# A change to a kernel

A Trainium2 kernel in Tile. Each change is traced through the code before it is run; then its result is given, and at the end why.

## The inputs

The reference program's inputs, by name, type and shape:

~~~text
x: float32 [32, 128, 2048]
cond_128: float32 [32, 128]
fside_S_0: float32 [128]
L0_cond_W0: float32 [128, 128]
L0_cond_b0: float32 [128]
L0_cond_W1: float32 [128, 128]
L0_cond_b1: float32 [128]
L0_cond_W2: float32 [128, 8]
L0_cond_b2: float32 [8]
L0_cond_weight: float32 [8, 128, 128, 1]
L0_cond_bias_k: float32 [8, 128]
L0_ffn_W: float32 [2048, 2048]
L0_ffn_bias: float32 [2048]
L0_ffn_A: float32 [16, 16, 2048]
L0_ffn_Bf: float32 [16, 2048, 16]
L0_ffn_coeffs: float32 [16]
L0_ffn_scales: float32 [16]
L1_cond_weight: float32 [128, 32, 9]
L1_cond_c_weight: float32 [128, 128]
L1_ffn_up: float32 [16, 128, 512]
L1_ffn_down: float32 [16, 512, 128]
L1_ffn_perm: int32 [2048]
~~~

## The kernel

This version passes the check below. Parts that the changes do not touch are left out, as marked.

~~~python
from contextlib import ExitStack
import concourse.bass as bass
import concourse.tile as tile
from concourse import mybir
from concourse.masks import make_identity
from concourse._compat import with_exitstack
FP = mybir.dt.float32
I32 = mybir.dt.int32
AF = mybir.ActivationFunctionType
ALU = mybir.AluOpType
AX = mybir.AxisListType
PSUM = bass.MemoryType.PSUM
DRAM = bass.MemoryType.DRAM
P = 128
B = 32
L = 2048
QW = 512
KEXP = 8
GR = 4
GC = 32
TAPS = 9
NPH = 4
NK = 4
NM = QW // NK
NQ = QW // 2
NCH = L // P
NH = 16
MC = 4
GB = 4
NG = B // GB
GT = GB * P
SLOTS = 24
SMALLS = (
    ("cond", B), ("W0", P), ("b0", 1), ("W1", P), ("b1", 1), ("W2", KEXP), ("b2", KEXP),
    ("bias_k", KEXP), ("cw", GR * P), ("fside", GR),
)
ROUNDS = ("P1", "P2", "P6", "P7", "P5", "P3", "P4")
THIRD = ("P2", "P6", "P7", "P5", "P3")
SKIP = (("P6", 3),)
@with_exitstack
def adaln_ffn_kernel(
    ctx: ExitStack,
    tc: tile.TileContext,
    x: bass.AP,
    xT: bass.AP,
    smalls: bass.AP,
    mixT: bass.AP,
    WT: bass.AP,
    fbias: bass.AP,
    A: bass.AP,
    BfT: bass.AP,
    coeffs: bass.AP,
    toep: bass.AP,
    ffw: bass.AP,
    perm: bass.AP,
    out: bass.AP,
):
    nc = tc.nc
    dram = ctx.enter_context(tc.tile_pool(name="dram", bufs=1, space=DRAM))
    const = ctx.enter_context(tc.tile_pool(name="const", bufs=1))
    agp = ctx.enter_context(tc.tile_pool(name="agp", bufs=2))
    big = ctx.enter_context(tc.tile_pool(name="big", bufs=SLOTS))
    psum = ctx.enter_context(tc.tile_pool(name="psum", bufs=1, space=PSUM))
    banks = [psum.tile([P, QW], FP, name=f"bank{i}", tag=f"bank{i}") for i in range(8)]
    def slot(name, shape=(P, L)):
        return big.tile(list(shape), FP, name=name, tag="s")
    def bank():
        return banks.pop(0)
    def done(*ps):
        banks.extend(ps)
    def halves(t):
        return [t[:, r * NQ : (r + 1) * NQ] for r in range(2)]
    def scratch(name, shape=(P, L)):
        return dram.tile(list(shape), FP, name=name, tag=name)
# ... lines 75 to 91 left out
    ident = const.tile([B, B], FP, name="ident", tag="ident")
    make_identity(nc, ident)
    mix = const.tile([P, KEXP, P], FP, name="mix", tag="mix")
    att_bc = const.tile([P, B * KEXP], FP, name="att_bc", tag="att_bc")
    aggb = const.tile([P, B], FP, name="aggb", tag="aggb")
    ctxb = const.tile([P, GR, B], FP, name="ctxb", tag="ctxb")
    ctx34 = const.tile([P, GR, B], FP, name="ctx34", tag="ctx34")
    pos = const.tile([P, NH], I32, name="pos", tag="pos")
    row = const.tile([P, NH], I32, name="row", tag="row")
    orow = const.tile([P, NG, NH], I32, name="orow", tag="orow")
    wsc = const.tile([P, 2], FP, name="wsc", tag="wsc")
    cs = const.tile([P, 4], FP, name="cs", tag="cs")
    a_sb = [slot(f"a_sb{h}", (P, 2, 2, 4, P)) for h in range(2)]
    bf_sb = [slot(f"bf_sb{h}", (P, 2, 2, QW)) for h in range(2)]
    def a_load(h, k0, k1):
        for ki in range(2):
            i0 = (2 * h + ki) * QW
            nc.sync.dma_start(
                a_sb[h][:, :, ki, k0:k1].rearrange("p c k i -> p c (k i)"),
                A[:, :, i0 + k0 * P : i0 + k1 * P],
            )
    def a_scale(h, k0, k1):
        for c in range(2):
            cols = a_sb[h][:, c, :, k0:k1]
            nc.vector.tensor_scalar(cols, cols, wsc[:, c : c + 1], None, ALU.mult)
    def b_load(h, q, o0=0, n=QW):
        i0 = (2 * h + q) * QW + o0
        nc.sync.dma_start(bf_sb[h][:, :, q, o0 : o0 + n], BfT[:, :, i0 : i0 + n])
    def warm_up():
        t = slot("warm", (P, QW))
        nc.vector.memset(t, 0.0)
        pw = bank()
        for _ in range(2):
            nc.tensor.matmul(pw, lhsT=t[:, 0:P], rhs=t, start=True, stop=True)
        done(pw)
    wsum = slot("wsum", (P, 2, 2, QW))
    def w_load(kh, oh, kc):
        t = slot(f"w_{kh}{oh}{kc}", (P, 2, 2, QW))
        nc.sync.dma_start(t.rearrange("p k o c -> p (k o c)"), WT[kh, oh, kc])
        return t
    def w_store(k, t):
        nc.gpsimd.dma_start(wb_d[k], t.rearrange("p k o c -> p (k o c)"))
    def w_make(k, t, between=lambda: None):
        kh, oh, kc = k
        for oi in range(2):
            for ki in range(2):
                pw = bank()
                n = QW // 2 if k == (0, 0, 0) and oi == 0 else QW
                for o0 in range(0, QW, n):
                    for c in range(2):
                        nc.tensor.matmul(
                            pw[:, o0 : o0 + n], lhsT=a_sb[kh][:, c, ki, kc],
                            rhs=bf_sb[oh][:, c, oi, o0 : o0 + n], start=(c == 0), stop=(c == 1),
                        )
                nc.vector.tensor_tensor(t[:, ki, oi], pw, t[:, ki, oi], ALU.add)
                done(pw)
                between()
        w_store(k, t)
    def a_combine(kh, tt):
        s = slot(f"sa_{kh}", (P, 4, 4, P))
        x11, x12, x21, x22 = (a_sb[kh][:, c, ki] for ki in range(2) for c in range(2))
        tt(s[:, 0], x21, x22, ALU.add)
        tt(s[:, 1], s[:, 0], x11, ALU.subtract)
        tt(s[:, 2], x11, x21, ALU.subtract)
        tt(s[:, 3], x12, s[:, 1], ALU.subtract)
        return {
            "P1": x11, "P2": x12, "P3": s[:, 3], "P4": x22,
            "P5": s[:, 0], "P6": s[:, 1], "P7": s[:, 2],
        }
    def b_combine(oh, tt):
# ... lines 162 to 165 left out
        ]
        def part():
            if parts:
                tt(*parts.pop(0), ALU.subtract)
        return part, {
            "P1": b11, "P2": b21, "P3": b22, "P4": t[:, 3],
            "P5": t[:, 0], "P6": t[:, 1], "P7": t[:, 2],
        }
    def w_make_two(ks, ts, sa, tb):
        pxs, pys, pzs = ([bank() for _ in ks] for _ in range(3))
        def product(n, ps, first, last, ki, oi):
            for (_, _, kc), p, t in zip(ks, ps, ts):
                nc.tensor.matmul(
                    p, lhsT=sa[n][:, kc], rhs=tb[n], start=first, stop=last, skip_group_check=True
                )
                nc.vector.tensor_tensor(t[:, ki, oi], p, t[:, ki, oi], ALU.add)
        product("P1", pxs, True, False, 0, 0)
        product("P2", pzs, True, True, 0, 0)
        done(*pzs)
        product("P6", pxs, False, False, 0, 1)
        product("P5", pys, True, False, 1, 1)
        product("P7", pxs, False, False, 1, 1)
        product("P3", pys, False, True, 0, 1)
        done(*pys)
        product("P4", pxs, False, True, 1, 0)
        done(*pxs)
        for k, t in zip(ks, ts):
            w_store(k, t)
    def row_sums(oh, t):
        for ki in range(2):
            nc.vector.tensor_tensor(wsum[:, oh], wsum[:, oh], t[:, ki], ALU.add)
    def inner_weights(name, ts, between=lambda kc: None):
        t1, t2, t4 = (slot(f"{name}_t{k}", (P, 4, QW)) for k in (1, 2, 4))
        tt = nc.gpsimd.tensor_tensor
        for kc, t in enumerate(ts):
            between(kc)
            b11, b12, b21, b22 = (t[:, ki, oi] for ki in range(2) for oi in range(2))
            tt(t1[:, kc], b12, b11, ALU.subtract)
            tt(t2[:, kc], b22, t1[:, kc], ALU.subtract)
            tt(t4[:, kc], b21, t2[:, kc], ALU.subtract)
        for t in ts:
            tt(t[:, 0, 1], t[:, 1, 1], t[:, 0, 1], ALU.subtract)
        return {
            "t4": t4,
            "P1": [t[:, 0, 0] for t in ts], "P2": [t[:, 1, 0] for t in ts],
            "P3": [t[:, 1, 1] for t in ts], "P7": [t[:, 0, 1] for t in ts],
            "P4": [t4[:, kc] for kc in range(4)], "P5": [t1[:, kc] for kc in range(4)],
            "P6": [t2[:, kc] for kc in range(4)],
        }
    def x_load(g, tp, kh):
        t = slot(f"xt_{g}{tp}{kh}", (P, 2, 2, QW))
        nc.sync.dma_start(t.rearrange("p k s c -> p (k s c)"), xT[g, tp, kh])
        return t
    def part_load(n, g, shape=(P, 2, 2, QW)):
        t = slot(f"{n}_{g}", shape)
        nc.sync.dma_start(t.rearrange("p k s c -> p (k s c)"), part_d[n, g])
        return t
    def part_store(n, g, t, eng=nc.gpsimd):
        eng.dma_start(part_d[n, g], t.rearrange("p k s c -> p (k s c)"))
    def pieces(out, a, b, op):
        for i in range(2):
            for j in range(2):
                nc.gpsimd.tensor_tensor(out[:, i, j], a[:, i, j], b[:, i, j], op)
    def x_loads(r, g):
        return {
            "P1": lambda: [x_load(g, 0, 0)],
            "P2": lambda: [x_load(g, 0, 1)],
            "P6": lambda: [x_load(g, 1, 0), x_load(g, 1, 1), x_load(g, 0, 0)],
            "P7": lambda: [part_load("s3", g)] if 1 < g < 6 else [x_load(g, 0, 0), x_load(g, 1, 0)],
            "P5": lambda: [part_load("s1", g)],
            "P4": lambda: [x_load(g, 1, 1)],
            "P3": lambda: [x_load(g, 0, 1), part_load("s2", g)],
        }[r]()
    def x_combine(r, g, ts):
        a = ts[0]
        tt = nc.gpsimd.tensor_tensor
        if r == "P6":
            b, c, a = ts
            pieces(b, b, c, ALU.add)
            part_store("s1", g, b)
            pieces(a, b, a, ALU.subtract)
            part_store("s2", g, a)
        elif len(ts) > 1:
            pieces(a, a, ts[1], ALU.subtract)
        xa[steps.index((r, g))] = a
        s = slot(f"s_{r}{g}", (P, 4, QW))
        a11, a12, a21, a22 = a[:, 0, 0], a[:, 1, 0], a[:, 0, 1], a[:, 1, 1]
        tt(s[:, 0], a21, a22, ALU.add)
        tt(s[:, 1], s[:, 0], a11, ALU.subtract)
        tt(s[:, 2], a11, a21, ALU.subtract)
        tt(s[:, 3], a12, s[:, 1], ALU.subtract)
        return {
            "P1": a11, "P2": a12, "P3": s[:, 3], "P4": a22,
            "P5": s[:, 0], "P6": s[:, 1], "P7": s[:, 2],
        }
    xa = {}
    SUMS = {
        "P1": (None, ("c00", "c01"), None),
        "P2": (None, ("c00",), ALU.add),
        "P6": (None, ("c01",), ALU.add),
        "P7": ("c01", ("c11", "c10"), None),
        "P5": (None, ("c01", "c11"), ALU.add),
        "P3": (None, ("c01",), ALU.add),
        "P4": ("c10", ("c10",), None),
    }
    def sum_store(r, g, acc):
        for n in SUMS[r][1]:
            if SUMS[r][2]:
                nc.gpsimd.dma_start(
                    part_d[n, g], acc.rearrange("p k s c -> p (k s c)"), accum_op=SUMS[r][2]
                )
            else:
                part_store(n, g, acc, nc.sync)
    def put(acc, fresh, si, oi, ps):
        to = acc[:, si, oi]
        if (si, oi) in fresh:
            nc.vector.tensor_tensor(to, ps, to, ALU.add)
        else:
            nc.scalar.copy(to, ps)
            fresh.update([(si, oi), (si, oi, 0), (si, oi, 1)])
    def begin(r, g, old):
        if old is not None:
            return old, {(si, oi, *h) for si in range(2) for oi in range(2) for h in ((), (0,), (1,))}
        return slot(f"m_{r}{g}", (P, 2, 2, QW)), set()
    def multiply(r, g, lhs, rhs, acc, between):
        px, py, pz = bank(), bank(), bank()
        acc, fresh = acc
        def add(si, oi, ps):
            put(acc, fresh, si, oi, ps)
        def product(k, ps, first, last):
            for kc in range(4):
                nc.tensor.matmul(
                    ps, lhsT=lhs[k][:, bass.ts(kc, P)], rhs=rhs[k][kc],
                    start=first and kc == 0, stop=last and kc == 3, skip_group_check=True,
                )
        product("P1", px, True, False)
        add(0, 0, px)
        between(0)
        product("P2", pz, True, True)
        add(0, 0, pz)
        done(pz)
        between(1)
        product("P6", px, False, False)
        add(0, 1, px)
        between(2)
        product("P5", py, True, False)
        add(1, 1, py)
        between(3)
        product("P7", px, False, False)
        add(1, 1, px)
        between(4)
        product("P3", py, False, True)
        add(0, 1, py)
        done(py)
        between(5)
        product("P4", px, False, True)
        add(1, 0, px)
        done(px)
        stores.append((r, g, acc))
    def third_weights(name, rhs):
        ops, quarters = [], []
        for i, k in enumerate(("P2", "P4")):
            t = slot(f"{name}_q{i}", (P, 4, 2, NQ))
            q = {"P1": [], "P2": [], "P3": [], "P4": [], "P5": [], "P6": [], "P7": []}
            for kc in range(2):
                (r11, r12), (r21, r22) = (halves(rhs[k][2 * h + kc]) for h in range(2))
                for n, r in zip(q, (r11, r21, r22, t[:, 3, kc], t[:, 0, kc], t[:, 1, kc], t[:, 2, kc])):
                    q[n].append(r)
                if i == 0:
                    tt = nc.gpsimd.tensor_tensor
                    tt(t[:, 0, kc], r12, r11, ALU.subtract)
                    tt(t[:, 1, kc], r22, t[:, 0, kc], ALU.subtract)
                    tt(t[:, 2, kc], r22, r12, ALU.subtract)
                    tt(t[:, 3, kc], r21, t[:, 1, kc], ALU.subtract)
            quarters.append(q)
        (r11, r12), (r21, r22) = (
            [rhs["t4"][:, 2 * h : 2 * h + 2, n * NQ : (n + 1) * NQ] for n in range(2)]
            for h in range(2)
        )
        ops = [
            (t[:, 0], r12, r11), (t[:, 1], r22, t[:, 0]), (t[:, 2], r22, r12), (t[:, 3], r21, t[:, 1])
        ]
        return quarters, ops
    def in_pair(r, g):
        return r in THIRD and (r, g // 2) not in SKIP
    def third_inputs(i, eng):
        (x11, x12), (x21, x22) = (
            [xa[n][:, 1, :, h * NQ : (h + 1) * NQ] for h in range(2)] for n in (i, i + 1)
        )
        tt = eng.tensor_tensor
        t = slot(f"sq_{i}", (P, 4, 2, NQ))
        tt(t[:, 0], x21, x22, ALU.add)
        tt(t[:, 1], t[:, 0], x11, ALU.subtract)
        tt(t[:, 2], x11, x21, ALU.subtract)
        tt(t[:, 3], x12, t[:, 1], ALU.subtract)
        return {
            "P1": x11, "P2": x12, "P3": t[:, 3], "P4": x22,
            "P5": t[:, 0], "P6": t[:, 1], "P7": t[:, 2],
        }
    def multiply_third(r, g, lhs, rhs, acc, between, quarters, sq):
        px, py = bank(), bank()
        acc, fresh = acc
        if sq:
            qx, qy, qz = bank(), bank(), bank()
            both = [held.pop(), (acc, fresh)]
        def add(si, oi, ps):
            put(acc, fresh, si, oi, ps)
        def product(k, ps, first, last):
            for kc in range(4):
                nc.tensor.matmul(
                    ps, lhsT=lhs[k][:, bass.ts(kc, P)], rhs=rhs[k][kc],
                    start=first and kc == 0, stop=last and kc == 3, skip_group_check=True,
                )
        def quarter(k, ps, first, last, *to):
            if not sq:
                return
            for i, out in enumerate(halves(ps)):
                for kc in range(2):
                    nc.tensor.matmul(
                        out, lhsT=sq[k][:, i, bass.ts(kc, P)], rhs=quarters[i][k][kc],
                        start=first and i == 0 and kc == 0, stop=last and i == 1 and kc == 1,
                        skip_group_check=True,
                    )
            for b, h in to:
                acc, fresh = both[b]
                part = acc[:, :, 0, h * NQ : (h + 1) * NQ]
                new = [si for si in range(2) if (si, 0, h) not in fresh]
                if not new:
                    nc.vector.tensor_tensor(
                        part, ps.rearrange("p (s n) -> p s n", s=2), part, ALU.add
                    )
                    continue
                for si, p in enumerate(halves(ps)):
                    if si in new:
                        nc.scalar.copy(part[:, si], p)
                        fresh.add((si, 0, h))
                    else:
                        nc.vector.tensor_tensor(part[:, si], p, part[:, si], ALU.add)
                if {(1, 0, 0), (1, 0, 1)} <= fresh:
                    fresh.add((1, 0))
        product("P1", px, True, False)
        add(0, 0, px)
        between(0)
        quarter("P1", qx if sq else None, True, False, (0, 0))
        quarter("P2", qz if sq else None, True, True, (0, 0))
        if sq:
            done(qz)
        product("P5", py, True, False)
        add(1, 1, py)
        between(1)
        quarter("P6", qx if sq else None, False, False, (0, 1))
        quarter("P5", qy if sq else None, True, False, (1, 1))
        product("P6", px, False, False)
        add(0, 1, px)
        between(2)
        quarter("P7", qx if sq else None, False, False, (1, 1))
        quarter("P3", qy if sq else None, False, True, (0, 1))
        if sq:
            done(qy)
        product("P3", py, False, True)
        add(0, 1, py)
        done(py)
        between(3)
        quarter("P4", qx if sq else None, False, True, (1, 0))
        if sq:
            done(qx)
        product("P7", px, False, True)
        add(1, 1, px)
        add(1, 0, px)
        done(px)
        between(4)
        between(5)
        if not sq:
            held.append((acc, fresh))
            return
        for b, (acc, _) in enumerate(both):
            stores.append((r, g - 1 + b, acc))
    held, stores = [], []
    def outer_weights(r, kc):
        def get(d):
            t = slot(f"wo_{r}{kc}", (P, 2, 2, QW))
            nc.sync.dma_start(t.rearrange("p k o c -> p (k o c)"), d)
            return t
        def w(kh, oh):
            return wb_d[kh, oh, kc]
        srcs = {
            "P6": [w(1, 1), w(0, 1), w(0, 0)],
            "P7": [t3_d[kc]],
            "P5": [w(0, 1), w(0, 0)],
            "P4": [w(1, 0), t2_d[kc]],
            "P3": [w(1, 1)],
        }[r]
        ts = [get(d) for d in srcs]
        def combine():
            def keep(d, t):
                nc.gpsimd.dma_start(d[kc], t.rearrange("p k o c -> p (k o c)"))
            if len(ts) > 1:
                pieces(ts[0], ts[0], ts[1], ALU.subtract)
            if len(ts) > 2:
                keep(t3_d, ts[0])
                pieces(ts[2], ts[0], ts[2], ALU.add)
                keep(t2_d, ts[2])
            return ts[-1 if len(ts) > 2 else 0]
        return combine
    ags = {}
    late, ins, pms, xgs, x1ts, va, vb, hts, open_ = {}, {}, {}, {}, {}, {}, {}, {}, {}
    def mixed_kernel(b, ks):
        if ks[0] == 0:
            ags[b] = agp.tile([P, P], FP, name=f"ags_{b}", tag="ag")
        ag = ags[b]
        for k in ks:
            att = att_bc[:, b * KEXP + k : b * KEXP + k + 1]
            if k == 0:
                nc.vector.tensor_scalar(ag, mix[:, 0], att, None, ALU.mult)
            else:
                nc.vector.scalar_tensor_tensor(ag, mix[:, k], att, ag, ALU.mult, ALU.add)
        if ks[-1] == KEXP - 1:
            nc.scalar.dma_start(ag_d[b // NCH][:, bass.ts(b % NCH, P)], ags.pop(b))
    def mix_loads(b):
        g, tp, s = b // GB, b % GB // 2, b % 2
        ag = agp.tile([P, P], FP, name=f"agl_{b}", tag="ag")
        nc.sync.dma_start(ag, ag_d[b // NCH][:, bass.ts(b % NCH, P)])
        u = slot(f"u_{b}", (P, NPH, QW))
        for oh in range(2):
# ... lines 490 to 496 left out
    def mix_bias(b):
        xt = ins[b][1]
        for f in range(NPH):
            nc.gpsimd.tensor_tensor(xt[:, f], xt[:, f], late["fb"][:, f], ALU.add)
    def mix_begin(b):
        pms[b] = [bank() for f in range(NPH)]
        for f, pm in enumerate(pms[b]):
            nc.scalar.mul(pm, late["w1"][:, f], aggb[:, b : b + 1])
    def mix_work(b):
        u, xt, ag = ins.pop(b)
        c, j = divmod(b, 2)
        if j == 0:
            xgs[c] = [slot(f"xg_{c}_{i}", (P, 2, 2, QW)) for i in range(2)]
        for f, pm in enumerate(pms.pop(b)):
            nc.tensor.matmul(
                pm, lhsT=ag, rhs=u[:, f], start=False, stop=True, skip_group_check=True
            )
            nc.vector.tensor_tensor(xt[:, f], pm, xt[:, f], ALU.add)
            done(pm)
            for i in range(2):
                nc.sync.dma_start(
                    xgs[c][i][f * GC : (f + 1) * GC, :, j], xt[i * 2 * GC : (i + 1) * 2 * GC, f]
                )
    def store(c, o, h, t):
        g, j = c // 2, c % 2
        nc.sync.dma_start(
            hx_d[g][:, o, j * 2 * P : (j + 1) * 2 * P].rearrange(
                "(p h s) t -> p h s t", h=2, s=2 * NM // GC
            )[:, h],
            t.rearrange("p k s j r c -> p (k s) (j r c)"),
        )
    def rows_tile(name):
        return slot(name, (P, 2, NM // GC, 2, GR, GC))
    def rows(t, k, i, v):
        for r in range(2):
            nc.vector.transpose(
                t[:, k, :, :, 2 * i + r].rearrange("p s j c -> p j s c"),
                v[:, r].rearrange("p j (s c) -> p j s c", c=GC),
            )
    def residual_rows(c, j, h):
# ... lines 537 to 546 left out
        if j == 1:
            store(c, 1, h, x1ts.pop((c, h)))
    def conv_inputs(c, i, part):
        xg = xgs[c][i].rearrange("p r j n -> p (r j) n")
        d = [xg[:, :, k * NM : (k + 1) * NM] for k in range(NK)]
        tt, stt = nc.vector.tensor_tensor, nc.vector.scalar_tensor_tensor
        low, high = xg[:, :, 0 : 2 * NM], xg[:, :, 2 * NM : 4 * NM]
        if i == 0 and part == 0:
            vb[c] = slot(f"vb_{c}", (P, 2, 2, 4 * NM))
        if part < 2:
            if part == 0:
                va[c, i] = slot(f"va_{c}{i}", (P, 4, 4 * NM))
            v = [va[c, i][:, q].rearrange("p (r m) -> p r m", r=4) for q in range(4)]
# ... lines 560 to 565 left out
            (o0, e0), (o1, e1) = ((t[:, :, 0:NM], t[:, :, NM : 2 * NM]) for t in oes)
            if part == 0:
                stt(oes[0], low, -4.0, high, ALU.mult, ALU.add)
                tt(v[0], e0, o0, ALU.add)
                tt(oes[1], high, low, ALU.subtract)
                stt(v[2], o1, 2.0, e1, ALU.mult, ALU.add)
            else:
                tt(v[1], e0, o0, ALU.subtract)
                stt(v[3], o1, -2.0, e1, ALU.mult, ALU.add)
        else:
            v0, v5 = (vb[c][:, i, q].rearrange("p (r m) -> p r m", r=4) for q in range(2))
            stt(v0, d[1], -5.0, d[3], ALU.mult, ALU.add)
# ... lines 578 to 580 left out
            stt(w5, d[0][:, :, 1:NM], 0.25, w5, ALU.mult, ALU.add)
    def conv_product(ps, k, i, v, first, last):
        for r, (out, rhs) in enumerate(zip(halves(ps), halves(v))):
            w = late["tw"][:, k - 1] if 1 <= k <= 4 else late["te"][:, k // 5]
            nc.tensor.matmul(
                out, lhsT=w[:, 2 * i + r], rhs=rhs,
                start=first and r == 0, stop=last and r == 1, skip_group_check=True,
            )
    def biased(out, ps, c, i, bias, scale):
        for r in range(2):
            for j in range(2):
                part = slice((2 * r + j) * NM, (2 * r + j + 1) * NM)
                b = 2 * c + j
                nc.scalar.activation(
                    out[:, part], ps[:, part], AF.Identity,
                    bias=bias[:, 2 * i + r, b : b + 1], scale=scale,
                )
    def conv_tile(c, i, name):
        return agp.tile([P, QW], FP, name=f"{name}_{c}{i}", tag=name, bufs=1)
    def conv_begin(c, i):
        px, py = bank(), bank()
        v = va[c, i]
        conv_product(px, 1, i, v[:, 0], True, False)
        conv_product(py, 3, i, v[:, 2], True, False)
        q, s = conv_tile(c, i, "cq"), conv_tile(c, i, "cs")
        biased(q, px, c, i, ctxb, 2.0)
        nc.scalar.mul(s, py, 2.0)
        open_[c, i] = px, py, q, s
    def conv_middle(c, i):
        px, py, q, s = open_[c, i]
        v = va[c, i]
        conv_product(px, 2, i, v[:, 1], False, False)
        conv_product(py, 4, i, v[:, 3], False, True)
        r = conv_tile(c, i, "cr")
        biased(r, py, c, i, ctxb, 2.0)
        nc.vector.tensor_tensor(q, q, px, ALU.subtract)
        nc.vector.tensor_tensor(s, s, py, ALU.subtract)
        nc.vector.tensor_tensor(v[:, 2], px, r, ALU.add)
        done(py)
        open_[c, i] = px, q, s, r
    def conv_end(c, i):
        px, q, s, r = open_.pop((c, i))
        y = va[c, i]
        pd = bank()
        conv_product(pd, 5, i, vb[c][:, i, 1], True, True)
        conv_product(px, 0, i, vb[c][:, i, 0], False, True)
        stt = nc.vector.scalar_tensor_tensor
        nc.vector.tensor_tensor(y[:, 1], q, s, ALU.add)
        stt(q, s, 4.0, q, ALU.mult, ALU.add)
        nc.vector.tensor_tensor(y[:, 3], pd, q, ALU.add)
        biased(y[:, 0], px, c, i, ctx34, 1.0)
        done(pd, px)
        stt(y[:, 0], r, 0.25, y[:, 0], ALU.mult, ALU.add)
    def conv_rows(c, i):
        if i == 0:
            hts[c] = [rows_tile(f"ht_{c}{h}") for h in range(2)]
        y = va.pop((c, i))
        for k in (1, 2, 3, 0):
            rows(hts[c][k // 2], k % 2, i, y[:, k].rearrange("p (r j m) -> p r j m", r=2, j=2))
        if i == 1:
            for h, t in enumerate(hts.pop(c)):
                store(c, 0, h, t)
    def stage(k, f):
        for c in range(B // 2):
            n = k - (8 * c - 21)
            if -2 <= n <= 9:
                f(c, n)
    def stage_first(c, n):
        if n in (-2, 1):
            mix_loads(2 * c + (n == 1))
        if n in (-1, 2):
            mix_bias(2 * c + (n == 2))
    def stage_second(c, n):
        if n in (6, 9):
            conv_middle(c, int(n == 9))
        if n in (5, 8):
            conv_inputs(c, int(n == 8), 1)
        if n in (0, 2):
            mix_begin(2 * c + n // 2)
    def stage_third(k):
        stage(k, third_products)
        stage(k, third_rest)
    def third_products(c, n):
        if n in (5, 8):
            conv_begin(c, int(n == 8))
        if n in (6, 9):
            conv_end(c, int(n == 9))
        if n in (0, 2):
            mix_work(2 * c + n // 2)
    def third_rest(c, n):
        if n in (6, 9):
            conv_rows(c, int(n == 9))
        if n == 3:
            residual_rows(c, 0, 0)
            residual_rows(c, 0, 1)
        if n in (4, 5, 7, 8):
            conv_inputs(c, int(n > 5), 2 * (n in (5, 8)))
        if n in (4, 5):
            residual_rows(c, 1, n - 4)
        if n == 8:
            xgs.pop(c)
    ws = []
    t_ring, gl_ring = [], []
    def rings():
        for i in range(3):
            t = slot(f"t_{i}", (P, 2, 2, GT))
            t_ring.extend(t[:, j] for j in range(2))
        for i in range(2):
            t = slot(f"gl_{i}", (P, MC, GT))
            gl_ring.extend(t[:, m] for m in range(MC))
    def gather(g, h, t):
        nc.gpsimd.indirect_dma_start(
            out=t.rearrange("p k t -> p (k t)"), out_offset=None,
            in_=hx_d[g].rearrange("l k t -> l (k t)"),
            in_offset=bass.IndirectOffsetOnAxis(ap=row[:, h : h + 1], axis=0),
        )
    def gather_two(k):
        for i in range(2):
            ts[k + i] = t_ring.pop(0)
            gather(*heads[k + i], ts[k + i])
    def ffn_up(g, h, t):
        gl = [gl_ring.pop(0) for m in range(MC)]
        w = ws[h // 2][:, h % 2]
        for m in range(MC):
            pu = bank()
            nc.tensor.matmul(
                pu, lhsT=w[:, m * P : (m + 1) * P], rhs=t[:, 0], start=True, stop=True
            )
            nc.scalar.activation(gl[m], pu, AF.Gelu)
            done(pu)
        return gl
    def ffn_down(g, h, gl, t):
        pd = bank()
        w = ws[h // 2][:, h % 2]
        for m in range(MC):
            nc.tensor.matmul(
                pd, lhsT=w[:, (MC + m) * P : (MC + m + 1) * P], rhs=gl[m],
                start=(m == 0), stop=(m == MC - 1),
            )
        gl_ring.extend(gl)
        nc.vector.tensor_tensor(t[:, 1], pd, t[:, 1], ALU.add)
        done(pd)
        nc.gpsimd.indirect_dma_start(
            out=out, out_offset=bass.IndirectOffsetOnAxis(ap=orow[:, g, h : h + 1], axis=0),
            in_=t[:, 1], in_offset=None,
        )
        t_ring.append(t)
    def pair(k):
        t = slot(f"ws{k}", (P, 2, 8 * P))
        nc.sync.dma_start(t.rearrange("p h w -> p (h w)"), ffw[k])
        ws.append(t)
    def late_loads():
        late["tw"] = slot("tw_l", (P, 4, GR, P))
        nc.sync.dma_start(late["tw"].rearrange("p k r c -> p (k r c)"), tw_d)
        late["w1"] = slot("w1", (P, NPH, QW))
        nc.sync.dma_start(late["w1"].rearrange("p f n -> p (f n)"), w1_d.to_broadcast([P, L]))
        late["fb"] = slot("fb", (P, NPH, QW))
        nc.sync.dma_start(
            late["fb"].rearrange("p f n -> p (f n)"), fbias.to_broadcast([P, L])
        )
    def small():
        sm = slot("small")
        used = [0]
        def take(rows, cols):
            used[0] += cols
            return sm[0:rows, used[0] - cols : used[0]]
        cond_s, w0, b0s, w1, b1s, w2, b2s, bk, cw, fb = (take(P, n) for _, n in SMALLS)
        nc.scalar.dma_start(sm[:, 0 : used[0]], smalls)
# ... lines 749 to 756 left out
        yield
        p0 = bank()
        nc.tensor.matmul(p0[:, :B], lhsT=w0, rhs=cond_s, start=True, stop=True)
        nc.scalar.activation(h0, p0[:, :B], AF.Gelu, bias=b0s)
        done(p0)
        yield
        p1 = bank()
        nc.tensor.matmul(p1[:, :B], lhsT=w1, rhs=h0, start=True, stop=True)
        nc.scalar.activation(h1, p1[:, :B], AF.Gelu, bias=b1s)
        done(p1)
        yield
        p2 = bank()
        nc.tensor.matmul(p2[:B, :KEXP], lhsT=h1, rhs=w2, start=True, stop=True)
        nc.vector.tensor_tensor(lg, p2[:B, :KEXP], b2s[0:B], ALU.add)
        done(p2)
        nc.vector.tensor_reduce(mx, lg, AX.X, ALU.max)
        nc.vector.tensor_scalar(lg, lg, mx, None, ALU.subtract)
        nc.scalar.activation(ex, lg, AF.Exp)
        nc.vector.tensor_reduce(su, ex, AX.X, ALU.add)
# ... lines 776 to 783 left out
        yield
        p3 = bank()
        nc.tensor.matmul(p3[:, : B * KEXP], lhsT=ones[0:B], rhs=adiag, start=True, stop=True)
        nc.vector.tensor_copy(att_bc, p3[:, : B * KEXP])
        done(p3)
        ab = att_bc.rearrange("p (b k) -> p b k", k=KEXP)
        nc.vector.tensor_scalar(aggb, ab[:, :, 0], bk[:, 0:1], None, ALU.mult)
# ... lines 791 to 794 left out
        for r in range(GR):
            p4 = bank()
            nc.tensor.matmul(
                p4[:, :B], lhsT=cw[:, r * P : (r + 1) * P], rhs=cond_s, start=True, stop=True
            )
            nc.vector.tensor_scalar(ctxb[:, r], p4[:, :B], fb[:, r : r + 1], None, ALU.add)
            done(p4)
        nc.vector.tensor_scalar(ctx34, ctxb, 0.75, None, ALU.mult)
        nc.vector.tensor_scalar(row, pos, 3, 9, ALU.bitwise_and, ALU.logical_shift_left)
# ... lines 804 to 816 left out
        col, line = take(GC, 4 * 16), take(GC, 4 * 16)
# ... lines 818 to 861 left out
        (kh, oh, kc) for kh, oh in ((0, 0), (0, 1), (1, 1), (1, 0)) for kc in range(4)
    ]
    steps = [(r, g) for r in ROUNDS for g in range(NG)]
    warm_up()
    nc.sync.dma_start(cs, coeffs)
# ... lines 867 to 882 left out
    nc.gpsimd.memset(wsum, 0.0)
    lhs, sa, tb = {}, {}, {}
    sa[0] = a_combine(0, nc.gpsimd.tensor_tensor)
    first = [wt.pop(k) for k in blocks[0:4]]
    part, tb[1] = b_combine(1, nc.vector.tensor_tensor)
    def make_first(kc):
        t = first[kc]
        if kc == 3:
            w_make(blocks[kc], t, part)
        else:
            w_make(blocks[kc], t)
        made.append(blocks[kc])
        if kc == 2:
            lhs[0] = x_combine(*steps[0], xs.pop(0))
        nc.gpsimd.tensor_tensor(wsum[:, 0, 1], wsum[:, 0, 1], t[:, 0, 1], ALU.add)
    rhs = inner_weights("P1", first, make_first)
    a_load(1, 0, 4)
    unsummed, unsummed_first = [], list(first)
    olds, sums = {}, {}
    chain = small()
    nxt, waiting, ts = {}, {}, {}
    heads = [(g, h) for g in range(NG) for h in range(NH)]
    def olds_load(i):
        r, g = steps[i]
        olds[i] = SUMS[r][0] and part_load(SUMS[r][0], g)
    def store_sums():
        for what in stores:
            sum_store(*what)
        stores.clear()
    def sum_begin(i):
        sums[i] = begin(*steps[i], olds.pop(i))
    for i, (r, g) in enumerate(steps):
        ri = i // NG
        last_round = ri + 1 == len(ROUNDS)
        if i == 0:
            olds_load(0)
        sum_begin(i)
        if i + 1 < len(steps):
            if i + 1 not in xs:
                xs[i + 1] = x_loads(*steps[i + 1])
            if not last_round:
                lhs[i + 1] = x_combine(*steps[i + 1], xs.pop(i + 1))
                if r in THIRD and g == 0:
                    quarters, quarter_ops = third_weights(r, rhs)
                if in_pair(r, g) and g % 2 == 0 and g > 0 and r != "P6":
                    sq = third_inputs(i, nc.gpsimd)
        if i + 1 < len(steps) and not last_round:
            olds_load(i + 1)
        ahead = i + 2 < len(steps) and ri > 0 and not last_round
        if ahead and steps[i + 2][0] != "P6":
            xs[i + 2] = x_loads(*steps[i + 2])
        store_sums()
        if g == NG - (1 if ri else 2) and ri < len(ROUNDS) - 1:
            nxt = inner_weights(ROUNDS[ri + 1], [nxt[kc] for kc in range(4)])
        if ri == 0:
            ks = blocks[4 + 2 * g : 6 + 2 * g]
            if ks:
                two = [wt.pop(k) for k in ks]
                w_make_two(ks, two, sa[ks[0][0]], tb[ks[0][1]])
                made.extend(ks)
                if g == 1:
                    a_scale(1, 0, 4)
                    sa[1] = a_combine(1, nc.gpsimd.tensor_tensor)
                if g == 3:
                    part, tb[0] = b_combine(0, nc.gpsimd.tensor_tensor)
                    for _ in range(4):
                        part()
                for k, t in zip(ks, two):
                    unsummed.append((k[1], t))
                    if k[:2] == (1, 0):
                        nxt[k[2]] = t
        elif ri + 1 < len(ROUNDS):
            for k, combine in waiting.items():
                nxt[k] = combine()
            waiting = {}
            if 2 <= g < 6:
                waiting[g - 2] = outer_weights(ROUNDS[ri + 1], g - 2)
        if last_round and g == 0:
            late_loads()
        if last_round and g == 2:
            late["te"] = mix.rearrange("p (k r) c -> p k r c", k=2)
            nc.sync.dma_start(mix.rearrange("p k c -> p (k c)"), te_d)
        k0 = 3 * (g - NG)
        if last_round:
            stage(k0, stage_first)
        def between(j):
            b = (ri - 1) * (NG - 2) + g + 1 if ri > 0 else g - (NG - 2)
            if (g in range(1, NG - 1) if ri > 0 else g >= NG - 2) and b < B and j < KEXP // 2:
                mixed_kernel(b, (2 * j, 2 * j + 1))
            if ri == 0 and j == 2:
                for k in blocks[6 + 2 * g : 8 + 2 * g]:
                    wt[k] = w_load(*k)
            if r in THIRD and j < 4 and quarter_ops:
                nc.vector.tensor_tensor(*quarter_ops.pop(0), ALU.subtract)
            if j == 3 and ahead and steps[i + 2][0] == "P6":
                xs[i + 2] = x_loads(*steps[i + 2])
            if ri == 0 and j in (1, 3) and unsummed:
                row_sums(*unsummed.pop())
            if ri == 0 and j == 5 and unsummed_first:
                t = unsummed_first.pop(0)
                tt = nc.vector.tensor_tensor
                tt(wsum[:, 0, 0], wsum[:, 0, 0], t[:, 0, 0], ALU.add)
                tt(wsum[:, 0], wsum[:, 0], t[:, 1], ALU.add)
            if last_round:
                if j == 3 and i + 1 < len(steps):
                    lhs[i + 1] = x_combine(*steps[i + 1], xs.pop(i + 1))
                    olds_load(i + 1)
                if j in (2, 4):
                    stage(k0 + j // 2, stage_first)
                if j % 2:
                    stage_third(k0 + j // 2)
                else:
                    stage(k0 + j // 2, stage_second)
        if ri == 0 and 1 < g < 6:
            other = x_load(g, 1, 0)
        if in_pair(r, g):
            multiply_third(
                r, g, lhs.pop(i), rhs, sums.pop(i), between, quarters, sq if g % 2 else None
            )
        else:
            multiply(r, g, lhs.pop(i), rhs, sums.pop(i), between)
        if ri == 0 and 1 < g < 6:
            pieces(other, xa[i], other, ALU.subtract)
            part_store("s3", g, other)
        xa.pop(i - 1, None)
        if in_pair(r, g) and g % 2 == 0 and (g == 0 or r == "P6"):
            sq = third_inputs(i, nc.vector)
        if last_round:
            store_sums()
        next(chain, None)
        if i > 5:
            next(chain, None)
        if last_round and g >= 6:
            pair(g - 6)
        if last_round and g == 7:
            rings()
            gather_two(0)
        if g == NG - 1 and ri + 1 < len(ROUNDS):
            rhs = nxt
            nxt = {}
    before = None
    for k, (g, h) in enumerate(heads):
        if k % 2 == 0 and k + 2 < len(heads):
            gather_two(k + 2)
        stage(k, stage_first)
        if k % 2 == 0 and k // 2 + 2 < NH // 2:
            pair(k // 2 + 2)
        t = ts.pop(k)
        gl = ffn_up(g, h, t)
        stage(k, stage_second)
        if before is not None:
            ffn_down(*before)
        stage_third(k)
        before = (g, h, gl, t)
    ffn_down(*before)
def kernel(**inputs):
    import numpy as np
    import concourse.bacc as bacc
    from concourse.bass_utils import run_bass_kernel_spmd
    a = {k: np.asarray(v) for k, v in inputs.items()}
    order = np.arange(L).reshape(NM, NK, NPH).transpose(2, 1, 0).ravel()
# ... lines 1044 to 1052 left out
    WT = a["L0_ffn_W"].T[:, order].reshape(2, 2, 4, P, 2, 2, QW)
# ... lines 1054 to 1057 left out
    smalls = {
# ... lines 1059 to 1064 left out
        "b2": np.tile(a["L0_cond_b2"], (P, 1)),
        "bias_k": a["L0_cond_bias_k"].T[chan],
        "cw": np.tile(cw1, (1, 1, NPH, 1)),
        "fside": np.tile(a["fside_S_0"].reshape(GR, GC).T, (NPH, 1)),
# ... lines 1069 to 1084 left out
    }
    nc = bacc.Bacc("TRN2", target_bir_lowering=False, num_devices=1)
    arrays, args = {}, []
    for name, v in laid.items():
        v = np.ascontiguousarray(v)
        arrays[f"in_{name}"] = v
        args.append(
            nc.dram_tensor(f"in_{name}", v.shape, mybir.dt.from_np(v.dtype), kind="ExternalInput").ap()
        )
    args.append(nc.dram_tensor("out_0", (NG * L, GT), FP, kind="ExternalOutput").ap())
# ... lines 1095 to 1097 left out
    o = r.results[0]["out_0"].reshape(NG, L, GB, P)
    return np.ascontiguousarray(o.transpose(0, 2, 3, 1)).reshape(B, P, L)
~~~

## The check

Each version is built for the chip and then run in the instruction-level simulator with its race detector on. The run must end, and the outputs must be finite and agree with the reference within bounds. A version can fail by a data race, a semaphore race, a deadlock, NaN or inf, wrong values, a read of memory that it has not written, or a refusal by the build. The simulator fills memory that was never written with NaN and refuses most reads of bytes that still belong to an earlier tile. Tile gives a tile its slot at its first write; tiles of one tag take their slots in the order in which the code first writes them, while other ready work may be reordered; a deadlock over slots is found when the kernel is built.

## Change 1, to the kernel above

~~~diff
--- before.py
+++ after.py
@@ -36,6 +36,7 @@
 )
 ROUNDS = ("P1", "P2", "P6", "P7", "P5", "P3", "P4")
 THIRD = ("P2", "P6", "P7", "P5", "P3")
+WIDE = {"P7": 3}
 SKIP = (("P6", 3),)
 @with_exitstack
 def adaln_ffn_kernel(
@@ -252,13 +253,14 @@
         a11, a12, a21, a22 = a[:, 0, 0], a[:, 1, 0], a[:, 0, 1], a[:, 1, 1]
         tt(s[:, 0], a21, a22, ALU.add)
         tt(s[:, 1], s[:, 0], a11, ALU.subtract)
-        tt(s[:, 2], a11, a21, ALU.subtract)
-        tt(s[:, 3], a12, s[:, 1], ALU.subtract)
+        tt(s[:, 3], a11, a21, ALU.subtract)
+        tt(s[:, 2], a12, s[:, 1], ALU.subtract)
+        xb[steps.index((r, g))] = s
         return {
-            "P1": a11, "P2": a12, "P3": s[:, 3], "P4": a22,
-            "P5": s[:, 0], "P6": s[:, 1], "P7": s[:, 2],
+            "P1": a11, "P2": a12, "P3": s[:, 2], "P4": a22,
+            "P5": s[:, 0], "P6": s[:, 1], "P7": s[:, 3],
         }
-    xa = {}
+    xa, xb = {}, {}
     SUMS = {
         "P1": (None, ("c00", "c01"), None),
         "P2": (None, ("c00",), ALU.add),
@@ -345,12 +347,31 @@
         ops = [
             (t[:, 0], r12, r11), (t[:, 1], r22, t[:, 0]), (t[:, 2], r22, r12), (t[:, 3], r21, t[:, 1])
         ]
-        return quarters, ops
+        wide, wide_ops = [], []
+        for i, k in enumerate(("P3", "P7") if name in WIDE else ()):
+            t = slot(f"{name}_q{i + 2}", (P, 4, 2, NQ))
+            q = {"P1": [], "P2": [], "P3": [], "P4": [], "P5": [], "P6": [], "P7": []}
+            for kc in range(2):
+                (r11, r12), (r21, r22) = (halves(rhs[k][2 * h + kc]) for h in range(2))
+                for n, r in zip(q, (r11, r21, r22, t[:, 3, kc], t[:, 0, kc], t[:, 1, kc], t[:, 2, kc])):
+                    q[n].append(r)
+                wide_ops += [
+                    (t[:, 0, kc], r12, r11), (t[:, 1, kc], r22, t[:, 0, kc]),
+                    (t[:, 2, kc], r22, r12), (t[:, 3, kc], r21, t[:, 1, kc]),
+                ]
+            wide.append(q)
+        return quarters, ops, wide, wide_ops
     def in_pair(r, g):
         return r in THIRD and (r, g // 2) not in SKIP
-    def third_inputs(i, eng):
+    def in_wide(r, g):
+        return g // 2 < WIDE.get(r, 0)
+    def third_inputs(i, eng, of=None):
         (x11, x12), (x21, x22) = (
-            [xa[n][:, 1, :, h * NQ : (h + 1) * NQ] for h in range(2)] for n in (i, i + 1)
+            [
+                (xb[n][:, 2:4] if of else xa[n][:, 1])[:, :, h * NQ : (h + 1) * NQ]
+                for h in range(2)
+            ]
+            for n in (i, i + 1)
         )
         tt = eng.tensor_tensor
         t = slot(f"sq_{i}", (P, 4, 2, NQ))
@@ -438,6 +459,65 @@
         if not sq:
             held.append((acc, fresh))
             return
+        for b, (acc, _) in enumerate(both):
+            stores.append((r, g - 1 + b, acc))
+    def multiply_wide(r, g, lhs, rhs, acc, between, quarters, sq):
+        px, py = bank(), bank()
+        acc, fresh = acc
+        own = acc, fresh
+        def product(k, ps, first, last):
+            for kc in range(4):
+                nc.tensor.matmul(
+                    ps, lhsT=lhs[k][:, bass.ts(kc, P)], rhs=rhs[k][kc],
+                    start=first and kc == 0, stop=last and kc == 3, skip_group_check=True,
+                )
+        product("P1", px, True, False)
+        put(acc, fresh, 0, 0, px)
+        product("P5", py, True, True)
+        put(acc, fresh, 1, 1, py)
+        put(acc, fresh, 0, 1, py)
+        done(py)
+        product("P6", px, False, True)
+        put(acc, fresh, 1, 0, px)
+        put(acc, fresh, 1, 1, px)
+        put(acc, fresh, 0, 1, px)
+        done(px)
+        between(0)
+        between(1)
+        if g % 2 == 0:
+            for j in range(2, 6):
+                between(j)
+            held.append(own)
+            return
+        both = [held.pop(), own]
+        chains = [[bank() for _ in range(3)] for _ in range(2)]
+        turns = (
+            ("P1", 0, True, False, ((0, 0),)), ("P2", 2, True, True, ((0, 0),)),
+            ("P6", 0, False, False, ((0, 1),)), ("P5", 1, True, False, ((1, 1),)),
+            ("P7", 0, False, False, ((1, 1),)), ("P3", 1, False, True, ((0, 1),)),
+            ("P4", 0, False, True, ((1, 0),)),
+        )
+        for n, (k, c, first, last, to) in enumerate(turns):
+            for two in range(2):
+                ps = chains[two][c]
+                for i, out in enumerate(halves(ps)):
+                    for kc in range(2):
+                        nc.tensor.matmul(
+                            out, lhsT=sq[two][k][:, i, bass.ts(kc, P)], rhs=quarters[two][i][k][kc],
+                            start=first and i == 0 and kc == 0, stop=last and i == 1 and kc == 1,
+                            skip_group_check=True,
+                        )
+                both_ps = ps.rearrange("p (s n) -> p s n", s=2)
+                for b, h in to:
+                    cols = slice(h * NQ, (h + 1) * NQ)
+                    part = both[b][0][:, :, two, cols]
+                    nc.vector.tensor_tensor(part, both_ps, part, ALU.add)
+                    if two:
+                        part = both[b][0][:, 1, 0, cols]
+                        nc.vector.tensor_tensor(part, both_ps[:, 1], part, ALU.add)
+            if n in (1, 2, 4, 5):
+                between((0, 2, 3, 0, 4, 5)[n])
+        done(*chains[0], *chains[1])
         for b, (acc, _) in enumerate(both):
             stores.append((r, g - 1 + b, acc))
     held, stores = [], []
@@ -923,7 +1003,7 @@
             if not last_round:
                 lhs[i + 1] = x_combine(*steps[i + 1], xs.pop(i + 1))
                 if r in THIRD and g == 0:
-                    quarters, quarter_ops = third_weights(r, rhs)
+                    quarters, quarter_ops, wide, wide_ops = third_weights(r, rhs)
                 if in_pair(r, g) and g % 2 == 0 and g > 0 and r != "P6":
                     sq = third_inputs(i, nc.gpsimd)
         if i + 1 < len(steps) and not last_round:
@@ -974,6 +1054,9 @@
                     wt[k] = w_load(*k)
             if r in THIRD and j < 4 and quarter_ops:
                 nc.vector.tensor_tensor(*quarter_ops.pop(0), ALU.subtract)
+            for _ in range(3):
+                if r in WIDE and wide_ops:
+                    nc.vector.tensor_tensor(*wide_ops.pop(0), ALU.subtract)
             if j == 3 and ahead and steps[i + 2][0] == "P6":
                 xs[i + 2] = x_loads(*steps[i + 2])
             if ri == 0 and j in (1, 3) and unsummed:
@@ -995,7 +1078,11 @@
                     stage(k0 + j // 2, stage_second)
         if ri == 0 and 1 < g < 6:
             other = x_load(g, 1, 0)
-        if in_pair(r, g):
+        if in_wide(r, g):
+            multiply_wide(
+                r, g, lhs.pop(i), rhs, sums.pop(i), between, (quarters, wide), g % 2 and (sq, sq2)
+            )
+        elif in_pair(r, g):
             multiply_third(
                 r, g, lhs.pop(i), rhs, sums.pop(i), between, quarters, sq if g % 2 else None
             )
@@ -1005,8 +1092,11 @@
             pieces(other, xa[i], other, ALU.subtract)
             part_store("s3", g, other)
         xa.pop(i - 1, None)
+        xb.pop(i - 1, None)
         if in_pair(r, g) and g % 2 == 0 and (g == 0 or r == "P6"):
             sq = third_inputs(i, nc.vector)
+        if in_wide(r, g) and g % 2 == 0:
+            sq2 = third_inputs(i, nc.vector, True)
         if last_round:
             store_sums()
         next(chain, None)
~~~

### Trace

1. The hunks, in order.
- `WIDE = {"P7": 3}`: a new constant.
- `x_combine`: slices 2 and 3 of `s` swap roles, and `s` is kept in `xb`. This touches tag "s" lifetimes.
- `third_weights`: two more "s" tiles `P7_q2`, `P7_q3` of shape (P,4,2,NQ), and 16 deferred `wide_ops`. `in_wide` is new, and `third_inputs` gains `of`.
- `multiply_wide`: new; uses 2 banks, then 6 banks, and calls `put`, `between`, `held`, `stores`.
- The caller unpacks four values.
- `between` pops 3 `wide_ops` per call.
- Dispatch to `multiply_wide` for r = "P7", g = 0..5.
- `xb.pop(i - 1, None)`, and `sq2` made at even g.

2. The swap. `"P3": s[:, 2]` is `a12 - s[:, 1]` and `"P7": s[:, 3]` is `a11 - a21`, the same values as before. `xb[n][:, 2:4]` therefore holds P3 at index 0 and P7 at index 1, matching `("P3", "P7")` in `wide`. `xb[i + 1]` is set by `x_combine` at the top of step i, before `sq2` is made. The pop at the end of step i removes only i-1, so both names exist.

3. Are the wide weights written before they are read? At g = 0, `between` runs for j = 0..5, giving 18 pops for 16 ops. The four `quarter_ops` go at j = 0..3. The first reads come at g = 1. Inside each kc, `t[:, 0, kc]` is written before `t[:, 1, kc]` reads it, in list order. Operands are fp32 SBUF on VectorE and start at partition 0.

4. Banks. `px`, `py` are returned before the six `chains` banks are taken, so 6 of 8 are held. `chain` advances only outside the multiply, and `between` takes no bank outside the last round. `between((0, 2, 3, 0, 4, 5)[n])` for n = 1, 2, 4, 5 gives 2, 3, 4, 5, so each j runs once. `start` is set once per bank, at i = 0, kc = 0. By the Trainium skill, PSUM — Partial Sum Buffer, that clears the bits of the whole bank, so the second half's first matmul overwrites and later turns add. Each added VectorE op has at most one PSUM input.

5. First writes of the accumulator. At even g, `SUMS["P7"][0]` is "c01", so `acc` is loaded and all parts count as fresh. This suggests every `put` adds. At odd g the same `olds_load` applies, so both accumulators are fully written by DMA before any add. No unwritten bytes are read.

6. The arithmetic, from `multiply`: (0,0) = P1+P2; (0,1) = P1+P6+P5+P3; (1,1) = P5+P1+P6+P7; (1,0) = P1+P6+P7+P4. In `multiply_wide` the direct part gives (0,0) += P1. `py` = P5 goes to (1,1) and (0,1). `px` = P1+P6 goes to (1,0), (1,1), (0,1). Still owed: P2→(0,0), P4→(1,0), P3→(0,1), P7→(1,1) and (1,0).
- `two = 0`: half 0 is P2 and half 1 is P4, added to `[:, :, 0, cols]`, which is (0,0) and (1,0).
- `two = 1`: half 0 is P3 and half 1 is P7, added to `[:, :, 1, cols]`, which is (0,1) and (1,1). The extra add puts half 1 into (1,0).
- The targets (b,h) copy those of `quarter`, and cumulative bank contents reach each target the same way.
All owed terms are covered, and the values are right.

7. Slots of tag "s", 24 in all, at P7 g = 1 (i = 25). The question is whether the live set fits at each first write. A slot frees only after its tile's last reader.
- Weights: `rhs` P1, P2, P3 and P7 all view the four `ts` tiles. `t1` and `t2` feed P5 and P6. `t4` is read by `quarter_ops` at g = 0 and as r11, r21 of P4 in `quarters`. That is 7. The P7 pair 3 still reads all of them.
- Quarter tiles: q0, q1, q2, q3 make 4, total 11.
- During the chains of g = 1: `sq`, `sq2` make 13. `xa[24]`, `xa[25]` are read as x11, x12, x22 (15), and `xb[24]`, `xb[25]` likewise (17). Two accumulators make 19.
- Traced at the top of step 25: `x_combine(26)` writes `s_P72` (its `a` was loaded in step 24), `olds_load(26)`, and `xs[27]` one tile since 1 < 3 < 6. That gives a26, s26, old26, x27 = 23.
- Other long-lived tiles: `wsum` and `small` belong to `chain`. With one `next` per step and two after i > 5, `chain` has had about 44 calls by i = 25. Its later yields are left out, so their release cannot be fixed.

8. The middle trips carry the next round's weights. `outer_weights("P5", g-2)` loads 2 tiles at g = 2..5, and `combine` keeps `ts[0]` until `inner_weights` at g = 7.
- Step g = 3 (i = 27): the fixed 11, sq, sq2, a26, a27, s26, s27, two accumulators = 19. Written ahead in trace order before the chains: s28 with a28, old28, x29 = 23. Then `nxt[0]` from g = 2 makes 24. Its partner tile is freed by `combine` at g = 3. `outer_weights(…, 1)` at g = 3 then loads two more, 26.
- These two loads can simply wait for a slot, provided no later first write is needed by the chains. `sq` for the pair is written at the top of step 26 and `sq2` at its end, both earlier. The chains of step 27 write no new tile, so the loads wait for slots that the chains free.

9. The binding point is therefore the write of `sq2`, the last tile the pair's chains need. Every tile first written before it must hold a slot.
- End of step 26 (g = 2): 11 fixed; a26, s26, old26; a27, s27, old27; `sq`; x28; two `wo` tiles whose `combine` is traced in step 27; `sq2`. That is 11+6+1+1+2+1 = 22. The accumulators of pair 0 were stored at step 26 and free on their own.
- End of step 28 (g = 4): 11 fixed; six for steps 28 and 29; `sq`; `xs[30]`, two tiles since g = 6 fails `1 < g < 6`; `nxt[0]`, `nxt[1]`; two `wo` for kc = 2; `sq2`. That is 11+6+1+2+2+2+1 = 25.
- Can any of the 25 free early? One `wo` partner is last read by `pieces` in step 29's `combine`. One `xs[30]` tile is last read by `pieces` in `x_combine(30)`. Both are GpSimd ops that write existing tiles, but under `tc.manual_schedule()` GpSimd issues in code order: only the `pieces` in `x_combine(30)` comes before the first write of s30, so only it can run ahead of `sq2`. It frees a slot, bringing the count to 24.
- `t4`: in `quarters[1]`, P1 and P2 are halves of `rhs["P4"]`, views of `t4`, so it stays counted.
- That leaves no slot for `wsum` and `small`. The passing code has an upper figure near g = 6 of 9+6+1+1+4+1 = 22 or more, which does not settle whether those two are gone; the deciding lines of `small` are left out.

10. Step 29 onward: s30, old30, x31 pair and the `wo` pair for kc = 3 wait behind the chains, which free eight tiles. Pair 3 has q2 and q3 released and runs as before. Under `tc.manual_schedule()` a DMA load blocked on a slot holds up everything written after it on its queue.

11. Weighing. Values, banks and first writes close in steps 2 to 6. The riskiest place is the slot for `sq2` at g = 4, where 25 tiles stand against `SLOTS = 24`. It closes through `pieces(a, a, ts[1], ALU.subtract)` in `x_combine(30)`, which frees one slot with no new tile written. A slot deadlock at build remains possible if either `wsum` or `small` were still live, which the printed lines do not show. The forecast is a pass, with deadlock the main risk.

Verdict before the run: it passes the check (chance of passing: 62 in 100).

### Result

The version passed the check.

## Why change 1 passed

A near version deadlocked:

~~~text
DeadlockException: Deadlock detected!
Tile m_P65_2164 (needed by I-2186, InstTensorCopy from kernel.py::286) is waiting for a slot of tag 's' of pool 'big' (bufs=24); all of that tag's slots are held by P6_q0_1712, P6_q1_1721, P6_q2_1722, P6_q3_1723, P6_t1_1608, P6_t2_1609, P6_t4_1610, m_P64_2100, s_P64_1982, s_P65_2111, s_P66_2175, sq_20_2154, sq_20_2159, wo_P60_1220, wo_P61_1285, wo_P62_1392, wo_P63_1452, wo_P70_1925, wo_P71_1987, wo_P72_2118, wo_P73_2180, xt_400_1959, xt_500_2054, xt_600_2152.
If the tiles on a line above must be live at the same time, raise bufs= for their tag or give some of them another tag.
  line 1185, in kernel: with tile.TileContext(nc) as tc:
~~~

From that version to this one:

~~~diff
--- before.py
+++ after.py
@@ -37,5 +37,5 @@
 ROUNDS = ("P1", "P2", "P6", "P7", "P5", "P3", "P4")
 THIRD = ("P2", "P6", "P7", "P5", "P3")
-WIDE = {"P6": 3, "P7": 3, "P5": 3, "P3": 3}
+WIDE = {"P7": 3}
 SKIP = (("P6", 3),)
 @with_exitstack
~~~

The tight place is tag "s", `SLOTS = 24`. By the checker's rule, tiles of one tag are first written in code order, and other ready work may move. A wide pair holds `q2`, `q3`, a second `sq` and the even step's `s` until the odd step's chains end.

`WIDE = {"P7": 3}` confines this to a round with `SUMS["P7"][0] == "c01"`. There `olds_load(i + 1)` writes the odd accumulator during the even step, so `sq2` is the last tile the chains need. At g = 4, 25 tiles are traced up to `sq2`. One partner, that of `xs[30]`, is freed by in-place `pieces(..., ALU.subtract)`, leaving 24.

The near version also widened P6, where `SUMS["P6"][0]` is `None`. `begin` makes `m_P65`, first written inside the odd step (I-2186, likely the copy in `put`), after `s_P66` and `wo_P73` have taken slots. The message lists 24 holders: 11 weight tiles, `m_P64`, three `s`, three `xt`, two `sq_20`, four `wo_P7`. Each is read by the chains that need `m_P65`, or later, so the 25th slot never comes.

In this version P6 keeps `multiply_third`, which at that point lacks `P6_q2`, `P6_q3`, one `sq_20` and `s_P64`: 20 of the listed holders, 21 tiles with `m_P65`. Widening P5 or P3 alone was not run, nor was the chip.

The trace in hindsight. Step 9 decided it: 25 tiles at `sq2`, 24 after one `pieces`, resting on step 5's loaded accumulators.

Step 9, "22 or more": the passing code at P7, g = 6 holds 9+6+1+1+4 = 21 once `combine` frees the last partner.

Steps 7, 9 and 11 left `wsum` and `small` open on left-out lines. The message lists neither as a holder at P6, g = 5, so both are gone before P7. The pass settles that no slot deadlock arises.

To carry over. When a change keeps tiles of a shared tag live across a pair of steps, find for each round it covers the last tile that must be first written before those tiles can be released, and count the tag's holders at that write. An accumulator first written inside the odd step comes after that step's prefetches; one loaded in the even step does not.
